# A change to a kernel

A Trainium2 kernel in Tile for eight cores. Each change is traced through the code before it is run; then its result is given, and at the end why.

## The inputs

From the reference program:

~~~python
kernel_name = 'mk_perceiver_d1_seqx_r2_0ef1a9'
~~~

The reference program's inputs, by name, type and shape, before any split over the cores:

~~~text
x: bfloat16 [1, 512, 512]
ctx_1024: bfloat16 [1, 8192, 512]
L0_xattn_Wq: bfloat16 [512, 512]
L0_xattn_bq: bfloat16 [512]
L0_xattn_Wk: bfloat16 [512, 512]
L0_xattn_bk: bfloat16 [512]
L0_xattn_Wv: bfloat16 [512, 512]
L0_xattn_bv: bfloat16 [512]
L0_xattn_We: bfloat16 [512, 512]
L0_xattn_be: bfloat16 [512]
L0_attn_W_qkva: bfloat16 [1536, 512]
L0_attn_gamma: bfloat16 [512]
L0_ffn_gate_w: bfloat16 [16, 512]
L0_ffn_w1: bfloat16 [16, 512, 512]
L0_ffn_w2: bfloat16 [16, 512, 512]
L0_ffn_shared_gu: bfloat16 [1024, 512]
L0_ffn_shared_down: bfloat16 [512, 512]
~~~

## The kernel

This version passes the check below.

~~~python
import concourse.bass as bass
import concourse.tile as tile
from concourse import mybir
BF = mybir.dt.bfloat16
F32 = mybir.dt.float32
I32 = mybir.dt.int32
ACT = mybir.ActivationFunctionType
ALU = mybir.AluOpType
AX = mybir.AxisListType
GROUPS = [list(range(8))]
SCALE = 1.0 / (32.0 ** 0.5)
LN_EPS = 1e-5
BIG = 1.0
MAGIC = float(0x5F3759DF)
TINY = LN_EPS * 1e-24 / 512.0
def input_shard_spec():
    every = ("core_a", "core_b", "hbm")
    return {
        "ctx_1024": (None, every, None),
        "L0_ffn_w1": (every, None, None),
        "L0_ffn_w2": (every, None, None),
    }
def kernel(tc, ins, outs):
    nc = tc.nc
    out = outs[0]
    pid = nc.partition_id()
    with tc.sbuf_pool(name="sb", bufs=1) as sb, \
            tc.psum_pool(name="ps", bufs=1, reuse_waits="tile") as psp, \
            tc.sbuf_pool(name="pp", bufs=6) as pp, \
            tc.manual_schedule():
        kept = {}
        def T(shape, dt, name):
            key = (name, *shape)
            if key not in kept:
                kept[key] = sb.tile(shape, dt, name=name)
            return kept[key]
        names = [0]
        def bank(b, shape=(128, 512)):
            names[0] += 1
            return psp.tile(list(shape), F32, name=f"b{names[0]}", offset=b * 2048)
        ring = [7]
        turn = [0]
        def ps_tile():
            turn[0] += 1
            return bank(ring[turn[0] % len(ring)])
        x = ins["x"][0]
        ctx = ins["ctx_1024"][0]
        xT = [T([128, 4, 256], BF, f"xT{c}") for c in range(2)]
        ctxT = [T([128, 4, 512], BF, f"ctxT{h}") for h in range(2)]
        wq = T([128, 4, 512], BF, "wq")
        wk = T([128, 4, 512], BF, "wk")
        wv = T([128, 4, 512], BF, "wv")
        we = T([128, 4, 512], BF, "we")
        w1T = [T([128, 4, 512], BF, f"w1T{e}") for e in range(2)]
        w2T = [T([128, 4, 512], BF, f"w2T{e}") for e in range(2)]
        wqg = T([128, 4, 1536], BF, "wqkvaT")
        guT = T([128, 4, 1024], BF, "guT")
        dnT = T([128, 4, 512], BF, "dnT")
        gwT = T([128, 4, 16], BF, "gwT")
        def wslice(key, lo, hi):
            return ins[key][:, lo:hi].rearrange("(k p) e -> p k e", p=128)
        nc.sync.dma_start_transpose(out=xT[0][:], in_=x[0:256, :])
        nc.scalar.dma_start_transpose(out=ctxT[0][:], in_=ctx[0:512, :])
        nc.sync.dma_start(out=wk[:, :, 0:128], in_=wslice("L0_xattn_Wk", 0, 128))
        nc.sync.dma_start(out=wq[:, :, 0:128], in_=wslice("L0_xattn_Wq", 0, 128))
        nc.scalar.dma_start(out=wv[:, :, 0:128], in_=wslice("L0_xattn_Wv", 0, 128))
        nc.scalar.preload_act_table_set("natural_log_exp_and_others")
        nc.sync.dma_start_transpose(out=ctxT[1][:], in_=ctx[512:1024, :])
        nc.sync.dma_start_transpose(out=xT[1][:], in_=x[256:512, :])
        for w, key in ((wq, "L0_xattn_Wq"), (wk, "L0_xattn_Wk"), (wv, "L0_xattn_Wv")):
            nc.sync.dma_start(out=w[:, :, 128:512], in_=wslice(key, 128, 512))
        nc.sync.dma_start(out=we[:], in_=wslice("L0_xattn_We", 0, 512))
        nc.sync.dma_start_transpose(out=wqg[:], in_=ins["L0_attn_W_qkva"][:, :])
        nc.sync.dma_start_transpose(out=gwT[:], in_=ins["L0_ffn_gate_w"][:, :])
        nc.sync.dma_start_transpose(out=guT[:], in_=ins["L0_ffn_shared_gu"][:, :])
        for e in range(2):
            nc.sync.dma_start_transpose(out=w1T[e][:], in_=ins["L0_ffn_w1"][e])
        nc.sync.dma_start_transpose(out=dnT[:], in_=ins["L0_ffn_shared_down"][:, :])
        for e in range(2):
            nc.sync.dma_start_transpose(out=w2T[e][:], in_=ins["L0_ffn_w2"][e])
        braw = T([20, 128], BF, "braw")
        for i, key in enumerate(("L0_xattn_bk", "L0_xattn_bq", "L0_xattn_be", "L0_attn_gamma", "L0_xattn_bv")):
            nc.gpsimd.dma_start(out=braw[4 * i:4 * i + 4, :], in_=ins[key][:].rearrange("(k p) -> k p", p=128))
        bcol = T([128, 20], F32, "bcol")
        bk, bq, be, gam = (bcol[:, 4 * i:4 * i + 4] for i in range(4))
        bvh = T([128, 4], BF, "bvh")
        be2 = T([128, 4], F32, "be2")
        ones = T([128, 128], BF, "ones")
        nc.vector.memset(ones[:], 1.0 / 512.0)
        id20 = T([20, 20], BF, "id20")
        nc.gpsimd.memset(id20[:], 1.0)
        nc.gpsimd.affine_select(out=id20[:], in_=id20[:], pattern=[[-1, 20]], compare_op=ALU.is_equal,
                                fill=0.0, base=0, channel_multiplier=1)
        ident = T([128, 128], F32, "ident")
        nc.gpsimd.memset(ident[:], 1.0)
        nc.gpsimd.affine_select(out=ident[:], in_=ident[:], pattern=[[-1, 128]], compare_op=ALU.is_equal,
                                fill=0.0, base=0, channel_multiplier=1)
        kT = T([128, 4, 1024], BF, "kT")
        qT = [T([128, 4, 256], BF, f"qT{c}") for c in range(2)]
        vaug = T([128, 8, 16, 33], BF, "vaug")
        nc.vector.memset(vaug[:, :, :, 32:33], 1.0)
        carry = [T([128, 4, 17], F32, f"carry{c}") for c in range(2)]
        nc.vector.memset(carry[0][:], 0.0)
        identb = T([128, 128], BF, "identb")
        sel = T([128, 16], BF, "sel")
        def make_sel():
            self32 = T([128, 16], F32, "self32")
            nc.vector.tensor_reduce(out=self32[:], in_=ident[:].rearrange("p (r a) -> p a r", a=16), axis=AX.X, op=ALU.add)
            nc.vector.tensor_copy(sel[:], self32[:])
            nc.vector.tensor_copy(identb[:], ident[:])
        epsb = T([128, 1], F32, "epsb")
        nc.vector.memset(epsb[:], LN_EPS)
        def warm(n, t):
            for i in range(n):
                nc.tensor.matmul(t[:, 0:128], lhsT=ones[:], rhs=ones[:], start=True, stop=True)
        def bc(ap, n=4):
            return ap.unsqueeze(1).to_broadcast([128, n, ap.shape[-1]])
        def rsqrt(out_, v, n, tag):
            t = T([128, n], F32, "nr" + tag)
            nc.vector.tensor_scalar(out=out_.bitcast(I32), in0=v.bitcast(I32), scalar1=-0.5, scalar2=MAGIC,
                                    op0=ALU.mult, op1=ALU.add)
            for _ in range(2):
                nc.vector.tensor_tensor(out=t[:], in0=out_, in1=out_, op=ALU.mult)
                nc.vector.scalar_tensor_tensor(out=t[:], in0=t[:], scalar=-0.5, in1=v, op0=ALU.mult, op1=ALU.mult)
                nc.vector.scalar_tensor_tensor(out=out_, in0=t[:], scalar=1.5, in1=out_, op0=ALU.add, op1=ALU.mult)
        def biases(t):
            nc.tensor.matmul(t[:, 0:20], lhsT=braw[:], rhs=id20[:], start=True, stop=True)
            nc.vector.tensor_copy(bcol[:], t[:, 0:20])
            nc.vector.tensor_copy(bvh[:], bcol[:, 16:20])
        def out_bias(t):
            for m in range(4):
                for k in range(4):
                    nc.tensor.matmul(t[:, m:m + 1], lhsT=we[:, k, m * 128:(m + 1) * 128], rhs=bvh[:, k:k + 1],
                                     start=(m == 0 and k == 0), stop=(m == 3 and k == 3))
            nc.vector.tensor_tensor(out=be2[:], in0=t[:, 0:4], in1=be, op=ALU.add)
        xsq = [T([128, 4, 256], BF, f"xsq{c}") for c in range(2)]
        xc = [T([128, 4, 256], BF, f"xc{c}") for c in range(2)]
        rstd = [T([128, 256], F32, f"rstd{c}") for c in range(2)]
        def q_mean(c, t):
            for k in range(4):
                nc.tensor.matmul(t[:, 0:256], lhsT=ones[:], rhs=xT[c][:, k, :], start=(k == 0), stop=(k == 3))
            for h in range(2):
                ks = slice(2 * h, 2 * h + 2)
                nc.vector.tensor_tensor(out=xc[c][:, ks], in0=xT[c][:, ks], in1=bc(t[:, 0:256], 2), op=ALU.subtract)
                if c == 0:
                    nc.scalar.activation(xsq[c][:, ks], xc[c][:, ks], ACT.Square)
                else:
                    nc.vector.tensor_tensor(out=xsq[c][:, ks], in0=xc[c][:, ks], in1=xc[c][:, ks], op=ALU.mult)
        def q_var(c, t):
            for k in range(4):
                nc.tensor.matmul(t[:, 0:256], lhsT=ones[:], rhs=xsq[c][:, k, :], start=(k == 0), stop=(k == 3))
            if c == 0:
                nc.scalar.activation(rstd[c][:], t[:, 0:256], ACT.Ln, bias=epsb[:])
                nc.scalar.activation(rstd[c][:], rstd[c][:], ACT.Exp, scale=-0.5)
            else:
                var = T([128, 256], F32, "qvar")
                nc.vector.tensor_scalar(out=var[:], in0=t[:, 0:256], scalar1=LN_EPS, scalar2=None, op0=ALU.add)
                rsqrt(rstd[c][:], var[:], 256, "q")
        def q_proj(pairs, t):
            for i, (c, g) in enumerate(pairs):
                for k in range(4):
                    nc.tensor.matmul(t[:, i * 256:(i + 1) * 256], lhsT=wq[:, k, g * 128:(g + 1) * 128], rhs=xc[c][:, k, :],
                                     start=(i == 0 and k == 0), stop=(i == len(pairs) - 1 and k == 3))
            for i, (c, g) in enumerate(pairs):
                tmp = pp.tile([128, 256], F32, name="qtmp")
                nc.vector.tensor_tensor(out=tmp[:], in0=t[:, i * 256:(i + 1) * 256], in1=rstd[c][:], op=ALU.mult)
                nc.vector.tensor_scalar(out=qT[c][:, g, :], in0=tmp[:], scalar1=bq[:, g:g + 1], scalar2=None, op0=ALU.add)
        def k_proj(g, h, t, eng="dve"):
            for k in range(4):
                nc.tensor.matmul(t, lhsT=wk[:, k, g * 128:(g + 1) * 128], rhs=ctxT[h][:, k, :], start=(k == 0), stop=(k == 3))
            dst = kT[:, g, h * 512:(h + 1) * 512]
            if eng == "act":
                nc.scalar.activation(dst, t, ACT.Identity, bias=bk[:, g:g + 1])
            else:
                nc.vector.tensor_scalar(out=dst, in0=t, scalar1=bk[:, g:g + 1], scalar2=None, op0=ALU.add)
        def v_proj(g, h, t):
            for i in range(4):
                for k in range(4):
                    nc.tensor.matmul(t[:, i * 128:(i + 1) * 128], lhsT=ctxT[h][:, k, i * 128:(i + 1) * 128],
                                     rhs=wv[:, k, g * 128:(g + 1) * 128], start=(i == 0 and k == 0), stop=(i == 3 and k == 3))
            nc.vector.tensor_copy(vaug[:, 4 * h:4 * h + 4, 4 * g:4 * g + 4, 0:32],
                                  t.rearrange("p (i h e) -> p i h e", i=4, h=4))
        r1 = [[T([128, 2, 2, 128], BF, f"r1_{c}_{g}") for g in range(4)] for c in range(2)]
        r2 = [T([128, 8, 16], F32, f"r2_{c}") for c in range(2)]
        r3 = [T([128, 8, 4, 32], BF, f"r3_{c}") for c in range(2)]
        rw = [T([128, 2, 16], F32, f"rw_{c}") for c in range(2)]
        r4 = [[T([128, 512], BF, f"r4_{c}_{q}") for q in range(2)] for c in range(2)]
        r5 = [[T([128, 512], BF, f"r5_{c}_{q}") for q in range(2)] for c in range(2)]
        every = [t for c in range(2) for t in (*r1[c], r2[c], r3[c], rw[c], *r4[c], *r5[c])]
        def scores(i, c, g, ktp, safe=False):
            ts = [bank(2 * ((2 * i + pr) % 3), (128, 2, 2, 256)) for pr in range(2)]
            for kt in range(2):
                for pr in range(2):
                    for hh in range(2):
                        j = 2 * pr + hh
                        ko = (2 * ktp + kt) * 128
                        nc.tensor.matmul(ts[pr][:, hh, kt, :], lhsT=kT[32 * j:32 * j + 32, g, ko:ko + 128],
                                         rhs=qT[c][32 * j:32 * j + 32, g, :], start=not safe or kt == 0, stop=not safe)
            if safe:
                for j in range(4):
                    for kt in range(2):
                        nc.tensor.matmul(ts[j // 2][:, j % 2, kt, :], lhsT=pick[32 * j:32 * j + 32, 4 * g + j, :],
                                         rhs=mT[c][32 * j:32 * j + 32, :],
                                         start=False, stop=kt == 1)
            ps = []
            for pr in range(2):
                p = pp.tile([128, 2, 2, 256], BF, name="P")
                nc.scalar.activation(p[:], ts[pr][:], ACT.Exp, scale=SCALE)
                ps.append(p)
            return ps
        def av(g, ktp, pr, p, acc):
            for kt in range(2):
                for hh in range(2):
                    j = 2 * pr + hh
                    for qc in range(2):
                        first = ktp == 0 and pr == 0 and kt == 0 and hh == 0 and qc == 0
                        last = ktp == 3 and pr == 1 and kt == 1 and hh == 1 and qc == 1
                        nc.tensor.matmul(acc[:, qc, j, :], lhsT=p[:, hh, kt, qc * 128:(qc + 1) * 128],
                                         rhs=vaug[:, 2 * ktp + kt, 4 * g + j, :], start=first, stop=last)
        def finish_group(c, g, acc, cc, sems):
            ob = T([128, 2, 2, 128], BF, f"ob{c}_{g}")
            nc.vector.tensor_copy(ob[:, :, 0, :].rearrange("p q (h e) -> p q h e", e=32), acc[:, :, :, 0:32])
            dst = ob[:, :, 1, :].rearrange("p q (h e) -> p q h e", e=32)
            if (c, g) == (1, 3):
                nc.scalar.activation(dst, acc[:, :, :, 32:33].to_broadcast([128, 2, 4, 32]), ACT.Identity)
            else:
                sb4 = T([128, 2, 4, 1], BF, f"sb4_{c}_{g}")
                nc.vector.tensor_copy(sb4[:], acc[:, :, :, 32:33])
                nc.gpsimd.tensor_copy(dst, sb4[:].to_broadcast([128, 2, 4, 32]))
            inc = cc.remote_dma_broadcast_einops(
                r1[c][g][:].rearrange("p q v e -> p (q v e)"), ob[:].rearrange("p q v e -> p (q v e)"),
                remote_sem=sems[g], rearrange="R (S a) f -> S (R a) f")
            cc.wait_inc(sems[g], inc, acquire=[r1[c][g][:]])
        an = [T([128, 4, 32], BF, f"an{c}") for c in range(2)]
        u = [T([128, 4, 32], F32, f"u{c}") for c in range(2)]
        def merge(c, gs):
            n = len(gs)
            po = ps_tile()
            for i, g in enumerate(gs):
                r = r1[c][g]
                for v in range(2):
                    for q in range(2):
                        o = (v * n + i) * 32 + 16 * q
                        nc.tensor.matmul(po[:, o:o + 16], lhsT=r[:, q, v, :], rhs=sel[:],
                                         start=(i == 0 and q == 0 and v == 0), stop=(i == n - 1 and q == 1 and v == 1))
            w = n * 32
            rs = T([128, w], F32, f"rS{c}_{gs[0]}")
            sl = slice(gs[0], gs[-1] + 1)
            nc.vector.reciprocal(rs[:], po[:, w:2 * w])
            nc.vector.tensor_tensor(out=an[c][:, sl, :].rearrange("p g t -> p (g t)"), in0=po[:, 0:w], in1=rs[:], op=ALU.mult)
            nc.vector.tensor_tensor(out=u[c][:, sl, :].rearrange("p g t -> p (g t)"), in0=po[:, w:2 * w], in1=rs[:], op=ALU.max)
        xb = [T([128, 4, 2, 16], F32, f"xb{c}") for c in range(2)]
        xbc = [T([128, 4, 32], F32, f"xbc{c}") for c in range(2)]
        xbh = T([128, 4, 2, 32], BF, "xbh")
        wem = T([128, 4, 128], BF, "wem")
        def own_x(c):
            src = xT[c][:].rearrange("p m (q r a) -> p m q r a", r=8, a=16)
            for m in range(4):
                nc.gpsimd.tensor_scalar(out=xb[c][:, m], in0=src[:, m, :, bass.ds(pid, 1), :].rearrange("p q r a -> p q (r a)"),
                                        scalar1=be2[:, m:m + 1], scalar2=None, op0=ALU.add)
            nc.gpsimd.tensor_copy(xbh[:, :, c, :], xb[c][:].rearrange("p m q a -> p m (q a)"))
        def centre_x(t):
            for m in range(4):
                nc.tensor.matmul(t[:, 0:64], lhsT=ones[:], rhs=xbh[:, m].rearrange("p c t -> p (c t)"), start=(m == 0), stop=(m == 3))
            for c in range(2):
                nc.vector.tensor_tensor(out=xbc[c][:], in0=xb[c][:].rearrange("p m q a -> p m (q a)"),
                                        in1=bc(t[:, c * 32:(c + 1) * 32]), op=ALU.subtract)
        def we_mean(g):
            s = T([128, 1], F32, f"wes{g}")
            nc.vector.tensor_reduce(out=s[:], in_=we[:, g, :], axis=AX.X, op=ALU.add)
            nc.vector.tensor_scalar(out=wem[:, g, :], in0=s[:].to_broadcast([128, 128]), scalar1=-1.0 / 512.0, scalar2=None,
                                    op0=ALU.mult)
        eps2 = {}
        for tag, val in (("a", TINY * 2.0 ** 42), ("f", LN_EPS)):
            eps2[tag] = T([128, 1], F32, "eps2" + tag)
            nc.vector.memset(eps2[tag][:], val)
        ln21 = T([128, 1], F32, "ln21")
        nc.vector.memset(ln21[:], 21.0 * 0.6931471805599453)
        def silu2(h, hid, n):
            t = pp.tile([128, 512], F32, name="s")
            nc.scalar.activation(t[:, 0:n], h, ACT.Tanh, scale=0.5)
            nc.vector.scalar_tensor_tensor(out=hid, in0=t[:, 0:n], scalar=1.0, in1=h, op0=ALU.add, op1=ALU.mult)
        def out_proj(c, gs, xp, first, last):
            for g in gs:
                for m in range(4):
                    wm = we[:, g, m * 128:(m + 1) * 128]
                    a = an[c][:, g, :]
                    nc.tensor.matmul(xp[:, m * 32:(m + 1) * 32], lhsT=wm, rhs=a, start=(first and g == gs[0] and m == 0), stop=False)
                    nc.tensor.matmul(xp[:, m * 32:(m + 1) * 32], lhsT=wem[:, g, :], rhs=a, start=False, stop=(last and m == 3 and g == gs[-1]))
        def out_plain(c, xq):
            for g in range(4):
                for m in range(4):
                    nc.tensor.matmul(xq[:, m * 32:(m + 1) * 32], lhsT=we[:, g, m * 128:(m + 1) * 128], rhs=an[c][:, g, :],
                                     start=(g == 0 and m == 0), stop=(g == 3 and m == 3))
        X = [{}, {}]
        def v3(ap):
            return ap.rearrange("p (m t) -> p m t", m=4)
        def inv_std(c, tag, st):
            rs = T([128, 32], F32, f"rs{tag}{c}")
            if c == 0:
                v = T([128, 32], F32, f"v{tag}{c}")
                nc.vector.tensor_scalar(out=v[:], in0=st[:, 0:32], scalar1=0.0 if tag == "a" else LN_EPS, scalar2=TINY,
                                        op0=ALU.add, op1=ALU.max)
                rsqrt(rs[:], v[:], 32, f"{tag}{c}")
            else:
                up = 2.0 ** 42 if tag == "a" else 1.0
                nc.scalar.activation(rs[:], st[:, 0:32], ACT.Ln, scale=up, bias=eps2[tag][:])
                nc.scalar.activation(rs[:], rs[:], ACT.Exp, scale=-0.5, bias=ln21[:] if tag == "a" else 0.0)
                nc.scalar.preload_act_table_set("exp_and_others")
            return rs
        def square_mean(c, tag, d):
            sq = T([128, 4, 32], BF, f"sq{tag}{c}")
            nc.vector.tensor_tensor(out=sq[:], in0=d[:], in1=d[:], op=ALU.mult)
            X[c]["sq" + tag] = sq
        def mean_mm(src):
            st = ps_tile()
            for m in range(4):
                nc.tensor.matmul(st[:, 0:32], lhsT=ones[:], rhs=src[:, m], start=(m == 0), stop=(m == 3))
            return st
        def s1_first(c, gs):
            X[c]["xp"] = ps_tile()
            out_proj(c, gs, X[c]["xp"], True, gs[-1] == 3)
        def s1_last(c):
            d = X[c]["d"] = T([128, 4, 32], F32, f"d{c}")
            nc.vector.tensor_tensor(out=d[:], in0=v3(X[c]["xp"][:, 0:128]), in1=xbc[c][:], op=ALU.add)
            square_mean(c, "a", d)
        def s2(c):
            d = X[c]["d"]
            st = mean_mm(X[c]["sqa"])
            rs = inv_std(c, "a", st)
            xn = X[c]["xn"] = T([128, 4, 32], BF, f"xn{c}")
            nc.vector.scalar_tensor_tensor(out=xn[:], in0=bc(rs[:]), scalar=TINY ** -0.5, in1=d[:], op0=ALU.min, op1=ALU.mult)
        def s2_x1(c):
            x1 = X[c]["x1"] = T([128, 4, 32], F32, f"x1_{c}")
            xq = ps_tile()
            out_plain(c, xq)
            nc.vector.tensor_tensor(out=x1[:], in0=v3(xq[:, 0:128]), in1=xb[c][:].rearrange("p m q a -> p m (q a)"), op=ALU.add)
        def s3(c, cc, sems):
            xn, x1 = X[c]["xn"], X[c]["x1"]
            hp = ps_tile()
            for i, e in enumerate([*range(8, 12), *range(4, 8), *range(4)]):
                for k in range(4):
                    nc.tensor.matmul(hp[:, i * 32:(i + 1) * 32], lhsT=wqg[:, k, e * 128:(e + 1) * 128], rhs=xn[:, k, :],
                                     start=(i == 0 and k == 0), stop=(i == 11 and k == 3))
            hq = hp[:, 256:384]
            tz = T([128, 4, 2, 16], F32, f"tz{c}")
            a, a0 = az[c], a0z[c]
            ypl = T([128, 2, 128], F32, f"ypl{c}")
            pl, yl = ypl[:, 0, :], ypl[:, 1, :]
            nc.scalar.activation(tz[:].rearrange("p m q t -> p (m q t)"), hp[:, 0:128], ACT.Tanh, scale=0.5)
            if c == 1:
                nc.scalar.preload_act_table_set("natural_log_exp_and_others")
            tv = tz[:].rearrange("p m q t -> p (m q) t")
            nc.vector.tensor_scalar(out=a[:, :, 1:16], in0=tv[:, :, 1:16], scalar1=0.5, scalar2=0.5, op0=ALU.mult, op1=ALU.add)
            nc.vector.tensor_scalar(out=a0[:, :, 0:1], in0=tv[:, :, 0:1], scalar1=0.5, scalar2=0.5, op0=ALU.mult, op1=ALU.add)
            a2 = a[:].rearrange("p s t -> p (s t)")
            nc.vector.tensor_tensor_scan(out=yl, data0=a2, data1=hp[:, 128:256],
                                         initial=0.0, op0=ALU.mult, op1=ALU.add)
            nc.vector.tensor_tensor_scan(out=pl, data0=a2, data1=a0[:].rearrange("p s t -> p (s t)"),
                                         initial=0.0, op0=ALU.mult, op1=ALU.add)
            cy = T([128, 16], F32, f"cy{c}")
            nc.vector.tensor_copy(cy[:], ypl[:].rearrange("p v (s t) -> p (v s) t", t=16)[:, :, 15])
            inc = cc.remote_dma_broadcast_einops(r2[c][:], cy[:], remote_sem=sems[4], repeat="R p f -> S p R f")
            cc.wait_inc(sems[4], inc, acquire=[r2[c][:]])
            nc.vector.tensor_tensor(out=yl, in0=yl, in1=hq, op=ALU.mult)
            nc.vector.tensor_tensor(out=pl, in0=pl, in1=hq, op=ALU.mult)
            nc.vector.tensor_tensor(out=yl, in0=yl, in1=x1[:].rearrange("p m t -> p (m t)"), op=ALU.add)
            X[c]["pl"], X[c]["yl"] = pl, yl
            if c == 1:
                nc.vector.tensor_copy(yaz[1][:, :, 0], carry[0][:, :, 16])
        def s4(c):
            pa, ya = paz[c], yaz[c]
            rr = r2[c][:].rearrange("p r (v m q) -> p v m q r", v=2, m=4, q=2)
            nc.vector.tensor_copy(pa[:, :, 1:17].rearrange("p m (q r) -> p m q r", q=2), rr[:, 0])
            nc.vector.tensor_copy(ya[:, :, 1:17].rearrange("p m (q r) -> p m q r", q=2), rr[:, 1])
            nc.vector.tensor_tensor_scan(out=carry[c][:].rearrange("p m s -> p (m s)"),
                                         data0=pa[:].rearrange("p m s -> p (m s)"),
                                         data1=ya[:].rearrange("p m s -> p (m s)"),
                                         initial=0.0, op0=ALU.mult, op1=ALU.add)
            x2 = X[c]["x2"] = T([128, 4, 32], F32, f"x2_{c}")
            mine = carry[c][:, :, 0:16].rearrange("p m (q r) -> p m q r", q=2)[:, :, :, bass.ds(pid, 1)]
            nc.vector.tensor_tensor(out=x2[:].rearrange("p m (q t) -> p m q t", q=2),
                                    in0=X[c]["pl"].rearrange("p (m q t) -> p m q t", m=4, q=2),
                                    in1=mine.to_broadcast([128, 4, 2, 16]), op=ALU.mult)
            yl = v3(X[c]["yl"])
            x2h = X[c]["x2h"] = T([128, 4, 32], BF, f"x2h{c}")
            nc.vector.tensor_tensor(out=x2h[:], in0=x2[:], in1=yl, op=ALU.add)
            nc.vector.tensor_tensor(out=x2[:], in0=x2[:], in1=yl, op=ALU.add)
        def s5(c):
            x2 = X[c]["x2"]
            mt = mean_mm(X[c]["x2h"])
            d3 = X[c]["d3"] = T([128, 4, 32], F32, f"d{c}")
            nc.vector.tensor_tensor(out=d3[:], in0=x2[:], in1=bc(mt[:, 0:32]), op=ALU.subtract)
            square_mean(c, "f", d3)
            x2l = X[c]["x2l"] = T([128, 4, 32], BF, f"x2l{c}")
            nc.gpsimd.tensor_tensor(out=x2l[:], in0=x2[:], in1=X[c]["x2h"][:], op=ALU.subtract)
        def s6(c, cc, sems):
            d3 = X[c]["d3"]
            st = mean_mm(X[c]["sqf"])
            rs = inv_std(c, "f", st)
            xf = X[c]["xf"] = T([128, 4, 32], F32, f"xf{c}")
            xh = X[c]["xh"] = T([128, 4, 32], BF, f"xh{c}")
            nc.vector.tensor_tensor(out=xh[:], in0=d3[:], in1=bc(rs[:]), op=ALU.mult)
            inc = cc.remote_dma_broadcast_einops(r3[c][:].rearrange("p r m t -> p r (m t)"), xh[:].rearrange("p m t -> p (m t)"),
                                                 remote_sem=sems[5], repeat="R p f -> S p R f")
            cc.wait_inc(sems[5], inc, acquire=[r3[c][:]])
            nc.vector.tensor_tensor(out=xf[:], in0=d3[:], in1=bc(rs[:]), op=ALU.mult)
        def s7_router(c, cc, sems):
            xf = X[c]["xf"]
            lg = ps_tile()
            for k in range(4):
                nc.tensor.matmul(lg[0:32, 0:16], lhsT=xf[:, k, :], rhs=gwf[:, k, :], start=(k == 0), stop=(k == 3))
            t8 = T([32, 8], F32, f"t8{c}")
            lgs = T([32, 16], F32, f"lgs{c}")
            nc.vector.tensor_copy(lgs[:], lg[0:32, 0:16])
            nc.vector.max(out=t8[:], in_=lgs[:])
            nm = T([32, 1], F32, f"nm{c}")
            nc.vector.tensor_scalar(out=nm[:], in0=t8[:, 0:1], scalar1=-1.0, scalar2=None, op0=ALU.mult)
            ex = T([32, 16], F32, f"ex{c}")
            nc.scalar.activation(ex[:], lgs[:], ACT.Exp, bias=nm[:])
            wt = T([32, 16], F32, f"wt{c}")
            ws = T([32, 1], F32, f"ws{c}")
            nc.vector.scalar_tensor_tensor(out=wt[:], in0=lgs[:], scalar=t8[:, 3:4], in1=ex[:], op0=ALU.is_ge, op1=ALU.mult)
            nc.vector.tensor_reduce(out=ws[:], in_=wt[:], axis=AX.X, op=ALU.add)
            nc.vector.reciprocal(ws[:], ws[:])
            nc.vector.tensor_scalar(out=wt[:], in0=wt[:], scalar1=ws[:, 0:1], scalar2=0.5, op0=ALU.mult, op1=ALU.mult)
            inc = cc.remote_dma_broadcast_einops(rw[c][:], wt[:], remote_sem=sems[6], repeat="R (q a) f -> S (R a) q f",
                                                 sizes={"a": 16})
            cc.wait_inc(sems[6], inc, acquire=[rw[c][:]])
        def s7_shared(c):
            xh = X[c]["xh"]
            gp = ps_tile()
            for i in range(8):
                for k in range(4):
                    nc.tensor.matmul(gp[:, i * 32:(i + 1) * 32], lhsT=guT[:, k, i * 128:(i + 1) * 128], rhs=xh[:, k, :],
                                     start=(i == 0 and k == 0), stop=(i == 7 and k == 3))
            sg = T([128, 128], F32, f"sg{c}")
            sh = X[c]["sh"] = T([128, 4, 32], BF, f"sh{c}")
            silu2(gp[:, 0:128], sg[:], 128)
            nc.vector.scalar_tensor_tensor(out=sh[:].rearrange("p m t -> p (m t)"), in0=sg[:], scalar=0.5, in1=gp[:, 128:256],
                                           op0=ALU.mult, op1=ALU.mult)
        def s8(c, n):
            e, i2 = divmod(n, 2)
            if n == 0:
                X[c]["hid"] = T([128, 2, 4, 256], BF, f"hid{c}")
            h = ps_tile()
            for i in range(2):
                for k in range(4):
                    io = (2 * i2 + i) * 128
                    nc.tensor.matmul(h[:, i * 256:(i + 1) * 256], lhsT=w1T[e][:, k, io:io + 128],
                                     rhs=r3[c][:, :, k, :].rearrange("p r (q a) -> p q r a", a=16),
                                     start=(i == 0 and k == 0), stop=(i == 1 and k == 3))
            silu2(h[:], X[c]["hid"][:, e, 2 * i2:2 * i2 + 2].rearrange("p i t -> p (i t)"), 512)
        def s9(c, q, e, cc, sems):
            if q == 0 and e == 0:
                wmy = X[c]["wmy"] = T([128, 2, 2], F32, f"wmy{c}")
                nc.vector.tensor_copy(wmy[:], rw[c][:, :, bass.ds(pid * 2, 2)])
            wmy, hid = X[c]["wmy"], X[c]["hid"]
            o = ps_tile()
            for i in range(4):
                nc.tensor.matmul(o[:], lhsT=hid[:, e, i, 128 * q:128 * q + 128], rhs=w2T[e][:, i, :],
                                 start=(i == 0), stop=(i == 3))
            if e == 0:
                o0 = X[c]["o0"] = pp.tile([128, 512], F32, name="s")
                nc.scalar.activation(o0[:], o[:], ACT.Identity, scale=wmy[:, q, 0:1])
            else:
                pt = T([128, 512], BF, f"pt{c}_{q}")
                nc.vector.scalar_tensor_tensor(out=pt[:], in0=o[:], scalar=wmy[:, q, 1:2], in1=X[c]["o0"][:],
                                               op0=ALU.mult, op1=ALU.add)
                inc = cc.remote_dma_broadcast_einops(r4[c][q][:], pt[:], remote_sem=sems[7 + q], rearrange="R (S a) f -> S (R a) f")
                cc.wait_inc(sems[7 + q], inc, acquire=[r4[c][q][:]])
        def s10(c, q):
            fp = X[c]["fp", q] = bank(6 + q)
            for i in range(4):
                nc.tensor.matmul(fp[0:16, :], lhsT=X[c]["sh"][:, i, 16 * q:16 * q + 16], rhs=dnT[:, i, :], start=(i == 0), stop=False)
            for m in range(4):
                for part in ("x2h", "x2l"):
                    nc.tensor.matmul(fp[0:16, m * 128:(m + 1) * 128], lhsT=X[c][part][:, m, 16 * q:16 * q + 16], rhs=identb[:],
                                     start=False, stop=False)
        def s11(c, q, cc, sems):
            fp = X[c]["fp", q]
            fo = T([16, 512], BF, f"fo{c}_{q}")
            nc.tensor.matmul(fp[0:16, :], lhsT=sel[:], rhs=r4[c][q][:], start=False, stop=True)
            nc.scalar.activation(fo[:, 0:256], fp[0:16, 0:256], ACT.Identity)
            nc.vector.tensor_copy(fo[:, 256:512], fp[0:16, 256:512])
            inc = cc.remote_dma_broadcast_einops(r5[c][q][:], fo[:], remote_sem=sems[9 + q], repeat="R a f -> S (R a) f")
            cc.wait_inc(sems[9 + q], inc, acquire=[r5[c][q][:]])
            nc.sync.dma_start(out=out[0, c * 256 + q * 128:c * 256 + (q + 1) * 128, :], in_=r5[c][q][:])
        okb = [T([128, 128], BF, f"ok{c}") for c in range(2)]
        cnt = T([128, 1], F32, "cnt")
        rc = T([128, 8], F32, "rc")
        flag = T([128, 1], I32, "flag")
        def guard(c):
            nc.gpsimd.tensor_scalar(out=okb[c][:], in0=u[c][:].rearrange("p g t -> p (g t)"), scalar1=BIG, scalar2=None,
                                    op0=ALU.is_le)
        def guard_send(cc, sem):
            t = ps_tile()
            for c in range(2):
                nc.tensor.matmul(t[:, 0:128], lhsT=ones[:], rhs=okb[c][:], start=c == 0, stop=c == 1)
            junk = T([128, 128], F32, "junk")
            nc.scalar.activation(junk[:], t[:, 0:128], ACT.Identity, accum_out=cnt[:])
            inc = cc.remote_dma_broadcast_einops(rc[:].unsqueeze(2), cnt[:], remote_sem=sem, repeat="R p f -> S p R f")
            cc.wait_inc(sem, inc, acquire=[rc[:]])
        def guard_read():
            n = 8
            while n > 1:
                n //= 2
                nc.gpsimd.tensor_tensor(out=rc[:, 0:n], in0=rc[:, 0:n], in1=rc[:, n:2 * n], op=ALU.add)
            nc.gpsimd.tensor_scalar(out=flag[:], in0=rc[:, 0:1], scalar1=511.9, scalar2=None, op0=ALU.is_lt)
        def row_max(cc, sem):
            mx = T([128, 4, 16], F32, "mx")
            gm = T([128, 64], F32, "gm")
            m2 = T([128, 2], F32, "m2")
            hl = T([128, 4, 4, 2, 16], BF, "hl")
            for cq in range(4):
                c, qc = divmod(cq, 2)
                for hd in range(16):
                    g, j = divmod(hd, 4)
                    for h in range(2):
                        t = ps_tile()
                        nc.tensor.matmul(t[:], lhsT=qT[c][32 * j:32 * j + 32, g, qc * 128:(qc + 1) * 128],
                                         rhs=kT[32 * j:32 * j + 32, g, h * 512:(h + 1) * 512], start=True, stop=True)
                        nc.vector.tensor_reduce(out=m2[:, h:h + 1], in_=t[:], axis=AX.X, op=ALU.max)
                    nc.vector.tensor_tensor(out=mx[:, cq, hd:hd + 1], in0=m2[:, 0:1], in1=m2[:, 1:2], op=ALU.max)
            inc = cc.remote_dma_broadcast_einops(rm[:], mx[:].rearrange("p c h -> p (c h)"), remote_sem=sem,
                                                 repeat="R p f -> S p R f")
            cc.wait_inc(sem, inc, acquire=[rm[:]])
            nc.vector.tensor_reduce(out=gm[:], in_=rm[:].rearrange("p r f -> p f r"), axis=AX.X, op=ALU.max)
            g3 = gm[:].rearrange("p (c h) -> p c h", c=4)
            for j in range(4):
                nc.vector.tensor_copy(hl[:, :, j, 0, :], g3)
                nc.vector.tensor_tensor(out=hl[:, :, j, 1, :], in0=g3, in1=hl[:, :, j, 0, :], op=ALU.subtract)
            for cq in range(4):
                c, qc = divmod(cq, 2)
                t = ps_tile()
                nc.tensor.matmul(t[:, 0:128], lhsT=hl[:, cq].rearrange("p j v h -> p (j v h)"), rhs=identb[:], start=True, stop=True)
                nc.vector.tensor_copy(mT[c][:, qc * 128:(qc + 1) * 128], t[:, 0:128])
            nc.vector.tensor_scalar(out=pick, in0=sel[:].unsqueeze(2).to_broadcast([128, 16, 128]), scalar1=-1.0, scalar2=None,
                                    op0=ALU.mult)
        rm = T([128, 8, 64], F32, "rm")
        mT = [T([128, 256], BF, f"mT{c}") for c in range(2)]
        pick = wq[:].rearrange("p k (h e) -> p (k h) e", e=128)
        gwf = T([128, 4, 16], F32, "gwf")
        az, a0z, paz, yaz = ([T(sh, F32, f"{n}{c}") for c in range(2)] for n, sh in
                             (("az", [128, 8, 16]), ("a0z", [128, 8, 16]), ("paz", [128, 4, 17]), ("yaz", [128, 4, 17])))
        for t in (*az, *a0z, *paz, *yaz):
            nc.gpsimd.memset(t[:], 0.0)
        extras = []
        done = set()
        extras = []
        done = {("q", 0, 0), ("k", 0, 0), ("v", 0, 0), *(("q", 1, g) for g in range(1, 4))}
        def ex(key, fn, *args):
            extras.append((key, lambda: fn(*args, ps_tile()[:])))
        def pop():
            key, fn = extras.pop(0)
            fn()
            done.add(key)
        def need(*key):
            while key not in done:
                pop()
        ex(("k", 0, 1), k_proj, 0, 1)
        ex(("m", 1), q_mean, 1)
        ex(("v", 0, 1), v_proj, 0, 1)
        ex(("s", 1), q_var, 1)
        ex(("q", 1, 0), q_proj, [(1, 0)])
        for g in range(1, 4):
            ex(("q", 0, g), q_proj, [(0, g), (1, g)])
            for h in range(2):
                ex(("k", g, h), k_proj, g, h)
                ex(("v", g, h), v_proj, g, h)
        order = [(0, 0), (1, 0), (0, 1), (0, 2), (0, 3), (1, 1), (1, 2), (1, 3)]
        steps = [(c, g, ktp) for c, g in order for ktp in range(4)]
        with tc.collective(replica_groups=GROUPS, shared_outs=[t[:] for t in (rc, *every)], sems=23) as cc:
            sems = [cc.sems[0:11], cc.sems[11:22]]
            wt_ = bank(6)
            warm(24, wt_)
            q_mean(0, bank(0))
            warm(8, wt_)
            biases(bank(2))
            q_var(0, bank(1))
            q_proj([(0, 0)], bank(3))
            nc.scalar.preload_act_table_set("exp_and_others")
            k_proj(0, 0, bank(4)[:], eng="act")
            v_proj(0, 0, bank(5)[:])
            P = {}
            acc = {}
            def do_av(i, pr):
                c, g, ktp = steps[i]
                need("v", g, ktp // 2)
                if (c, g) not in acc:
                    acc[c, g] = bank(6, (128, 2, 4, 33))
                av(g, ktp, pr, P[i][pr], acc[c, g])
                if ktp == 3 and pr == 1:
                    finish_group(c, g, acc[c, g], cc, sems[c])
            def gamma_fold(k):
                nc.gpsimd.tensor_scalar(out=wqg[:, k, :], in0=wqg[:, k, :], scalar1=gam[:, k:k + 1], scalar2=None, op0=ALU.mult)
            s0, s1 = sems
            plan = [
                (42, lambda: out_bias(ps_tile())), (42, lambda: own_x(0)), (42, lambda: own_x(1)),
                (45, lambda: merge(0, [0, 1, 2, 3])),
                (46, lambda: centre_x(ps_tile())),
                (47, lambda: (s1_first(0, [0, 1, 2, 3]), s1_last(0))),
                (48, lambda: s2(0)),
                (49, lambda: s2_x1(0)),
                (51, lambda: s3(0, cc, s0)),
                (54, lambda: s4(0)),
                (55, lambda: s5(0)),
                (56, lambda: s6(0, cc, s0)),
                (58, lambda: s7_shared(0)),
                (59, lambda: s7_router(0, cc, s0)),
                (61, lambda: s8(0, 0)),
                (63, lambda: s8(0, 1)),
            ]
            for k in range(4):
                gamma_fold(k)
            nc.gpsimd.tensor_copy(gwf[:], gwT[:])
            dve = {8: make_sel, 10: lambda: we_mean(0), 12: lambda: we_mean(1), 14: lambda: we_mean(2), 16: lambda: we_mean(3)}
            n = len(steps)
            for i in range(n + 1):
                if i < n:
                    c, g, ktp = steps[i]
                    need("q", c, g)
                    need("k", g, ktp // 2)
                    P[i] = scores(i, c, g, ktp)
                if i >= 2:
                    do_av(i - 2, 1)
                def slot(s):
                    if extras:
                        if s:
                            pop()
                    else:
                        while plan and plan[0][0] <= 2 * i + s and i < n:
                            plan.pop(0)[1]()
                early = i >= 1 and steps[i - 1][2] == 0
                slot(early)
                if i >= 1:
                    do_av(i - 1, 0)
                slot(not early)
                if i in dve:
                    dve[i]()
            do_av(n - 1, 1)
            assert not plan and not extras
            ring[:] = [0, 1, 2, 3, 4, 5]
            turn[0] = -1
            merge(1, [0, 1, 2])
            guard(0)
            s8(0, 2)
            s1_first(1, [0, 1, 2])
            nc.scalar.preload_act_table_set("natural_log_exp_and_others")
            merge(1, [3])
            out_proj(1, [3], X[1]["xp"], False, True)
            s1_last(1)
            s2(1)
            s2_x1(1)
            s8(0, 3)
            s3(1, cc, s1)
            s9(0, 0, 0, cc, s0)
            s9(0, 0, 1, cc, s0)
            s9(0, 1, 0, cc, s0)
            s9(0, 1, 1, cc, s0)
            guard(1)
            s4(1)
            s5(1)
            s10(0, 0)
            s6(1, cc, s1)
            s10(0, 1)
            s7_shared(1)
            s7_router(1, cc, s1)
            guard_send(cc, cc.sems[22])
            s11(0, 0, cc, s0)
            s11(0, 1, cc, s0)
            for k in range(4):
                s8(1, k)
            s10(1, 0)
            s9(1, 0, 0, cc, s1)
            s9(1, 0, 1, cc, s1)
            guard_read()
            s10(1, 1)
            s9(1, 1, 0, cc, s1)
            s9(1, 1, 1, cc, s1)
            s11(1, 0, cc, s1)
            s11(1, 1, cc, s1)
        redo = nc.values_load(flag[0:1, 0:1], min_val=0, max_val=1, skip_runtime_bounds_check_because="a comparison's result")
        with tc.If(redo > 0):
            with tc.collective(replica_groups=GROUPS, shared_outs=[t[:] for t in (rm, *every)], sems=23) as cc:
                sems = [cc.sems[0:11], cc.sems[11:22]]
                ring[:] = [7]
                row_max(cc, cc.sems[22])
                for c in range(2):
                    sm = sems[c]
                    for g in range(4):
                        ac = bank(6, (128, 2, 4, 33))
                        for ktp in range(4):
                            ps = scores(ktp, c, g, ktp, safe=True)
                            for pr in range(2):
                                av(g, ktp, pr, ps[pr], ac)
                        finish_group(c, g, ac, cc, sm)
                    ring[:] = [0, 1, 2, 3, 4, 5]
                    merge(c, [0, 1, 2, 3])
                    s1_first(c, [0, 1, 2, 3])
                    s1_last(c)
                    s2(c)
                    s2_x1(c)
                    s3(c, cc, sm)
                    s4(c)
                    s5(c)
                    s6(c, cc, sm)
                    s7_shared(c)
                    s7_router(c, cc, sm)
                    for n in range(4):
                        s8(c, n)
                    for q in range(2):
                        for e in range(2):
                            s9(c, q, e, cc, sm)
                    for q in range(2):
                        s10(c, q)
                        s11(c, q, cc, sm)
                    ring[:] = [7]
~~~

## The check

Each version is built for the chip and then run in the instruction-level simulator with its race detector on. The run must end, and the outputs must be finite and agree with the reference within bounds. A version can fail by a data race, a semaphore race, a deadlock, NaN or inf, wrong values, a read of memory that it has not written, or a refusal by the build. The simulator fills memory that was never written with NaN and refuses most reads of bytes that still belong to an earlier tile. Tile gives a tile its slot at its first write; tiles of one tag take their slots in the order in which the code first writes them, while other ready work may be reordered; a deadlock over slots is found when the kernel is built. The race detector takes semaphore waits and drains, with what follows from them, as order. Queue order serves between TensorE's matmuls and transposes, except in the row-tile case below; on another engine it does not order a compute instruction's write after an earlier compute instruction's read, whatever the distance. It also counts as data races, when nothing orders them, two engines on one PSUM bank and 32-partition quadrant, reads included; two matmuls from different row tiles of one tiling mode into one bank and quadrant; and two Pool instructions in which different Q7 cores both read or both write the same 16 partitions, the cores being counted from each operand's start partition. A wait on an engine's compute instruction covers its earlier compute instructions. Most reads of SBUF or PSUM bytes last written under another tensor's name are refused, padding included.

## Change 1, to the kernel above

~~~diff
--- before.py
+++ after.py
@@ -10,7 +10,7 @@
 GROUPS = [list(range(8))]
 SCALE = 1.0 / (32.0 ** 0.5)
 LN_EPS = 1e-5
-BIG = 1.0
+BIG = 1e26
 MAGIC = float(0x5F3759DF)
 TINY = LN_EPS * 1e-24 / 512.0
 def input_shard_spec():
@@ -205,7 +205,7 @@
             ps = []
             for pr in range(2):
                 p = pp.tile([128, 2, 2, 256], BF, name="P")
-                nc.scalar.activation(p[:], ts[pr][:], ACT.Exp, scale=SCALE)
+                nc.scalar.activation(p[:], ts[pr][:], ACT.Exp, scale=SCALE if safe else SCALE * 300)
                 ps.append(p)
             return ps
         def av(g, ktp, pr, p, acc):
~~~

### Trace

1. The diff, hunk by hunk.
 - `BIG = 1.0` becomes `BIG = 1e26`. It is read once, in `guard`, as the scalar of an `is_le` on `u[c]` that writes `okb[c]`.
 - In `scores`, the Exp scale becomes `SCALE if safe else SCALE * 300`. It touches the values of the pool tiles `P`. No bank, semaphore, tag, shape or index changes.

2. What did the old `BIG` do? `merge` writes `rs` as the reciprocal of the sum in `po[:, w:2 * w]`, then `u` with `op=ALU.max` of the sum and `rs`. The larger of a positive number and its reciprocal is at least 1. `u <= 1.0` thus holds only for a sum of exactly 1, so the old kernel set `flag` on practically any input and ran the block under `tc.If(redo > 0)`. That block already supplies the checked output.

3. What does the new limit demand? An element is good when both the sum and its reciprocal are at most 1e26, about e^60. `guard_send` multiplies by `ones` = 1/512. One column over 128 partitions and two `c` gives 256/512 = 0.5, 128 columns give 64, and eight cores give 512. `guard_read` sets `flag` when the total is below 511.9. One bad row and head spoils 32 partitions, a loss of 32/512 = 0.0625, leaving 511.9375, which is not flagged. Two spoil 64 elements and leave 511.875, which is flagged. The limit therefore needs two bad pairs of 8192.

4. Will two pairs be bad at 300 times the scale? The input distribution is not printed. With a score spread near 0.2 before the change, the exponents spread by about 60, and the largest of 1024 keys passes 88, the fp32 overflow. Nearly all sums then exceed e^60. Only if all scores stayed below roughly 0.18 would the fast result, a much sharpened softmax, survive as the output. Ordinary weights make that unlikely.

5. Can overflow hide from the guard? An infinite `P` times the ones column of `vaug` gives an infinite sum in `acc`. `merge` multiplies by `sel`, which holds zeros, so infinity times zero gives NaN in neighbouring columns. Reciprocal and max yield NaN or infinity; `is_le` is false for either, so `okb` is 0. `cnt`, `rc` and `flag` come only from these finite zeros and ones. `flag` is 1 on all cores, because every core adds the same eight entries. The value bounds 0 and 1 hold.

6. Does the fast tail stop on bad values? NaN runs through `an`, `d`, `xn`, the scans, `lgs`, `wt` and the sends. None of these values becomes an address or a loop count: the dynamic slices use `pid`, and the router masks by multiplication. The bitcast in `rsqrt` works on bits. The check asks that outputs be finite; whether the simulator objects to an intermediate NaN is not shown, and this is the main doubt.

7. Does NaN persist into the redo? `scores(..., safe=True)` rewrites its banks with `start=not safe or kt == 0`. For `hh` 0 and 1 the tile is 4 KiB, one bank per `hh`, so kt 0 clears each bank and kt 1 overwrites. The Trainium skill's PSUM page says a matmul on a cleared bit overwrites, so old NaN is not added.

8. The persistent SBUF tiles are next. `az` columns 1 to 15, `a0z` column 0, and `paz` and `yaz` columns 1 to 16 are all rewritten; the zero columns were never touched by NaN. `yaz[1][:, :, 0]` takes `carry[0][:, :, 16]` after the redo's `s4(0)` has rewritten it. `r1` to `r5` and `rw` are received again before use. `qT`, `kT`, `vaug`, `xb`, `xbc`, `we` and `wqg` depend on no score. `row_max` reads `qT` and `kT` directly, so `mT` is finite.

9. Does the safe Exp change? With `safe=True` the expression is `SCALE`, and the maxima are subtracted beforehand. The redo's results equal the old ones. `SCALE * 300` is about 53.03, a legal immediate scale. The order of instructions and all increments stay, so no race or deadlock is added.

10. Weighing: wrong values require scores too small to trip the guard, which is unlikely. The riskiest new access is the fast path's overflowing `P`, closed by `okb` being 0 and by the redo rewriting `r5` and `out`. An objection to NaN on the way remains the strongest failure. The forecast is a pass by way of the redo.

Verdict before the run: it passes the check (chance of passing: 57 in 100).

### Result

The version produced NaN or inf.

~~~text
concourse.bass_interp.WorkerFailure: Worker process crashed during simulation: 1 (exit code 1), 2 (exit code 1), 3 (exit code 1), 4 (exit code 1), 5 (exit code 1), 6 (exit code 1), 7 (exit code 1), 8 (exit code 1)
Worker 1 raised bass_rust.NonfiniteError: dt.float32@b8_340_set:[[1024, 128], [1, 1024]]_acted has 77621 nonfinite elements, 59.220123291015625%
(The other workers' errors are in this exception's `raised`, and on stderr.)
~~~

## Why change 1 failed

Another version passed the same check. Against the failing version:

~~~diff
--- before.py
+++ after.py
@@ -205,7 +205,7 @@
             ps = []
             for pr in range(2):
                 p = pp.tile([128, 2, 2, 256], BF, name="P")
-                nc.scalar.activation(p[:], ts[pr][:], ACT.Exp, scale=SCALE if safe else SCALE * 300)
+                nc.scalar.activation(p[:], ts[pr][:], ACT.Exp, scale=SCALE if safe else SCALE * 7.5)
                 ps.append(p)
             return ps
         def av(g, ktp, pr, p, acc):
~~~

The line at fault is `nc.scalar.activation(p[:], ts[pr][:], ACT.Exp, scale=SCALE if safe else SCALE * 300)`. The name in the message locates it: `bank` numbers its tiles, seven are taken before the loop (`wt_`, then banks 0, 2, 1, 3, 4, 5), so `b8` is the first tile of `scores(0, 0, 0, 0)`, with 2·2·256 = 1024 columns as printed. `_acted` is likely the activation's result.

The scale is about 53.03 and fp32 exp overflows near 88.7, so any raw score above about 1.67 (0.296 after the ordinary scale) gives infinity. The count fits: 77621 of 131072 is 59.22%. The run stops at the first Exp of `scores` (the Exp in `q_var(0, ...)` comes earlier and keeps its scale), long before `guard` or the redo.

The check lists "NaN or inf" as a failure, and the message supplies the deciding rule: a nonfinite activation result on the way fails the run, whatever is discarded later.

`SCALE * 7.5` moves the overflow to a scaled score near 11.8, and that run passed, so the checker met no infinity in it. It removes the overflow for these inputs only. Whether its output came through the redo is not shown.

On a chip, by the code, only the checker objects: infinite sums make `is_le` false, `flag` becomes 1, and the safe branch, at plain `SCALE` with maxima subtracted, rewrites `out` (not run).

The trace in hindsight. Step 6 rightly said that the text did not show whether the simulator objects to an intermediate NaN: the printed check names "NaN or inf" without saying that an intermediate value counts, and only the message shows that it does. Steps 4 and 5 had already argued that `P` overflows, so the forecast hung on that one question; step 10 went wrong by ranking recovery by the redo above the first event met. Step 6 also looked only at values from `merge` onward, although the first nonfinite value is the Exp's own result in `scores`.

Step 4 guessed a spread near 0.2. In the failing tile 59% of scaled scores lie above 0.296, so they are larger and not centred on zero. Its conclusion that sums overflow stands.

The counts recheck: 512 with losses of 0.0625 per bad pair in step 3, and one bank per `hh` in step 7. Steps 7 to 9 are sound by the code, but the failing run never reached the redo. No second fault was named.

To carry over. When a change raises the scale of an Exp on a speculative path with a later redo, compare the largest scaled score with 88.7 first: this checker stops at the first nonfinite activation result, so a guard that would discard it comes too late.
